# A change to a kernel

A Trainium2 kernel in raw Bass. Each change is traced through the code before it is run; then its result is given, and at the end why.

## The inputs

From the reference program:

~~~python
kernel_name = 'mk_perceiver_d1_seqx_r8_22f2fb'
~~~

The reference program's inputs, by name, type and shape:

~~~text
x: float32 [4, 128, 128]
ctx_1024: float32 [4, 2048, 128]
mask_Bx1xSxS2_if1: int32 [4, 1, 128, 2048]
L0_xattn_Wq: float32 [128, 128]
L0_xattn_bq: float32 [128]
L0_xattn_Wk: float32 [128, 128]
L0_xattn_bk: float32 [128]
L0_xattn_Wv: float32 [128, 128]
L0_xattn_bv: float32 [128]
L0_xattn_Wo: float32 [128, 128]
L0_xattn_bo: float32 [128]
L0_attn_wq: float32 [128, 128]
L0_attn_bq: float32 [128]
L0_attn_wk: float32 [128, 128]
L0_attn_bk: float32 [128]
L0_attn_wv: float32 [128, 128]
L0_attn_bv: float32 [128]
L0_ffn_W_exp: float32 [128, 512]
L0_ffn_b_exp: float32 [512]
L0_ffn_up_weights: float32 [9, 256, 2, 2]
L0_ffn_up_bias: float32 [512]
L0_ffn_down_weights: float32 [9, 256, 2, 2]
L0_ffn_W_con: float32 [512, 128]
L0_ffn_b_con: float32 [128]
L0_ffn_down_bias: float32 [128]
~~~

## The kernel

This version passes the check below. Parts that the changes do not touch are left out, as marked.

~~~python
from contextlib import ExitStack
import concourse.bass as bass
from concourse import mybir
F32 = mybir.dt.float32
BF16 = mybir.dt.bfloat16
I32 = mybir.dt.int32
ALU = mybir.AluOpType
ACT = mybir.ActivationFunctionType
AX = mybir.AxisListType
EPS = 1e-5
ROW = (0, 8, 16, 24, 35, 43)
MAX_ROW = 32
# ... lines 13 to 17 left out
def perceiver_block(nc, x, ctxT_in, mask, w_q, w_k, w_v, w_o, a_wqT, a_wkT, a_wvT, w_exp, b_exp, w_up, w_block, w_row,
                    up_bias, w_down, w_conT, bias_cols, bias_rows, out, q_scratch, k_scratch, q_full, row_scratch):
    B, S, D = x.shape
    KEYS = ctxT_in.shape[2]
    H, DK = 16, 8
    KT = KEYS // 128
    PAIRS = H // 2
    QUADS = H // 4
    G = B * QUADS
    CHUNKS = KEYS // 512
    WAVES = G * CHUNKS
    HID = w_exp.shape[1]
    HB = HID // 128
    STAGES = w_up.shape[0]
    MROWS = 3
    assert S == 128 and D == 128 and CHUNKS == 4 and HB == 4
    with ExitStack() as es:
        def sb(name, shape, dt=F32):
            return es.enter_context(nc.sbuf_tensor(name, shape, dt))
        def psum(name, shape):
            return es.enter_context(nc.psum_tensor(name, shape, F32))
        def sem(name):
            return es.enter_context(nc.semaphore(name))
        x_sb = sb("x_sb", [128, B, D])
        xo_sb = sb("xo_sb", [128, B, D])
# ... lines 43 to 48 stand in the diff
        qrest = sb("qrest", [128, B * S])
# ... lines 50 to 56 stand in the diff
        rows = sb("rows", [128, 4, D])
        out_bias = sb("out_bias", [128, D])
        wq_sb, wk_sb, wv_sb, wo_sb = (sb(n, [128, D]) for n in ("wq_sb", "wk_sb", "wv_sb", "wo_sb"))
        aq_sb, ak_sb, av_sb = (sb(n, [128, D]) for n in ("aq_sb", "ak_sb", "av_sb"))
        ctxT = sb("ctxT", [128, KEYS])
        kparts = sb("kparts", [128, 3, KEYS], BF16)
        krest = sb("krest", [128, 2, 512])
        kstack = sb("kstack", [128, 2, PAIRS, KEYS], BF16)
        qstack = sb("qstack", [128, PAIRS, B * S], BF16)
# ... lines 66 to 95 left out
        stage_w = sb("stage_w", [128, 2, 2 * HID])
# ... lines 97 to 103 left out
        row_w = sb("row_w", [BLOCK, STAGES - INNER, 2 * BLOCKS])
# ... lines 105 to 113 left out
        mask_sb = kstack[:, 0, :, :].rearrange("p a k -> p (a k)").bitcast(I32).rearrange("p (b k) -> p b k", b=B)
        g_mem = kstack[:].rearrange("p a b k -> p (a b k)").bitcast(F32)
        g_kT, g_keep, g_drop, g_s, g_pT, g_v, g_mask = (g_mem[:, KEYS * i:KEYS * i + KEYS] for i in range(7))
# ... lines 117 to 119 left out
        ps_c = psum("ps_c", [128, 2, 2, 512])
        ps_o = psum("ps_o", [128, 512])
        ps_m = psum("ps_m", [128, 512])
        in_x, in_x1, in_wq, in_wk, in_wv, in_rows, in_tail = map(sem, ("in_x", "in_x1", "in_wq", "in_wk", "in_wv", "in_rows", "in_tail"))
        in_ctx = [sem(f"in_ctx{c}") for c in range(CHUNKS)]
        in_ffn, in_row, row_out = sem("in_ffn"), sem("in_row"), sem("row_out")
        in_stage = [sem("in_stage0"), sem("in_stage1")]
        q_out = [sem("q_out0"), sem("q_out1")]
        q_in = [sem("q_in0"), sem("q_in1")]
        k_out_first = [sem("k_out_first0"), sem("k_out_first1")]
# ... lines 130 to 136 stand in the diff
        act = sem("act_chain")
        stage_done = sem("stage_done")
        consts = sem("consts")
        var_ready, rstd_ready, xn_ready, xnT_ps, xnT_ready, q_ps, qf_ready, q_split = map(
            sem, ("var_ready", "rstd_ready", "xn_ready", "xnT_ps", "xnT_ready", "q_ps", "qf_ready", "q_split"))
        k_ps, k1_ready, krest_ready, k2_ready, k3_ready, v_ps, v_ready, vt_ones = map(
            sem, ("k_ps", "k1_ready", "krest_ready", "k2_ready", "k3_ready", "v_ps", "v_ready", "vt_ones"))
        a_ps, a_max, pv_done = map(sem, ("a_ps", "a_max", "pv_done"))
        b_ps = [sem("b_ps0"), sem("b_ps1")]
        p_ready = [sem("p_ready0"), sem("p_ready1")]
        negmax_ready, mparts_ready, m_ps, m_ready = map(sem, ("negmax_ready", "mparts_ready", "m_ps", "m_ready"))
        oT_ready, o_ps, osum_ready, att_ready = map(sem, ("oT_ready", "o_ps", "osum_ready", "att_ready"))
        tail_ps, tail_sb, t_var, t_rs, x1v_ready, xo_ready, t_xn_ready, s_max_ready = map(
            sem, ("tail_ps", "tail_sb", "t_var", "t_rs", "x1v_ready", "xo_ready", "t_xn_ready", "s_max_ready"))
        up_b_ready, down_ready, out_bias_ready, up_ps, gelu_ready, dn_tps, w_dn_ready, dn_ps, y_ready = map(
            sem, ("up_b_ready", "down_ready", "out_bias_ready", "up_ps", "gelu_ready", "dn_tps", "w_dn_ready", "dn_ps", "y_ready"))
        mask_in = sem("mask_in")
        mask_read, low_ready, low_ps, low_read, flag_ready = map(
            sem, ("mask_read", "low_ready", "low_ps", "low_read", "flag_ready"))
        q_saved, g_in_q, g_in_mask, g_mask_read, g_k_ready, g_qh_ready, g_s_ps, g_max_ready, g_p_ready = map(
            sem, ("q_saved", "g_in_q", "g_in_mask", "g_mask_read", "g_k_ready", "g_qh_ready", "g_s_ps", "g_max_ready", "g_p_ready"))
        g_pT_ps, g_pT_ready, g_o_ps, g_o_read, g_dve = map(
            sem, ("g_pT_ps", "g_pT_ready", "g_o_ps", "g_o_read", "g_dve"))
        def chain_of(eng, s):
            n = [0]
            def link(ins, wait=True):
                n[0] += 1
                ins.then_inc(s, 1)
                if wait:
                    eng.wait_ge(s, n[0])
            return link
        LEAD = 6
        TAIL = ["turn_att", "project", "turn_x1", "qkv", "scores", "turn_p", "self_out", "turn_x2"]
# ... lines 170 to 172 left out
        def shared_task(n, place):
            b, at = divmod(n, CHUNKS * QUADS)
            g, c = divmod(n, CHUNKS)
            if (c, place) == (1, 0) and g >= 1:
                return "out", g - 1, "out", 0
            if (c, place) == (3, 0) and g + 1 < G:
                return "max", g + 1, "max", 0
            if (n, place) == (WAVES - 1, 1):
                return "ffn", 0, "down", 0
            if 1 <= b and b + 1 < B and (at, place) in PREP_AT:
                return ("prep", b + 1) + PREP_AT[at, place]
            if b >= 1 and (at, place) in TAIL_AT:
                return "tail", b - 1, TAIL_AT[at, place], 0
            return None
        def freed_by(task):
            kind, b, what, c = task
# ... lines 189 to 199 left out
        K_BANK = (ps_c[:, 0, 0, :], ps_c[:, 0, 1, :], ps_c[:, 1, 0, :], ps_c[:, 1, 1, :])
        V_BANK = (ps_a[:, 0, :], ps_a[:, 1, :], ps_o[:], ps_m[:])
        K1_BANK = (ps_a[:, 0, :], ps_a[:, 1, :], ps_o[:], ps_m[:])
        V1_BANK = (ps_a[:, 0, :], ps_a[:, 1, :], ps_o[:], ps_m[:])
        order = ([("max", 0, "max", 0)] + [shared_task(n, place) for n in range(WAVES) for place in range(2)]
                 + [("out", G - 1, "out", 0)] + [("tail", B - 1, what, 0) for what in TAIL])
        order = [t for t in order if t]
        before = {order[0]: (v_ready, 2 * CHUNKS)}
        for task, earlier in zip(order[1:], order):
            before[task] = freed_by(earlier)
        G_PREP = [("k", c) for c in range(CHUNKS)] + [("v", c) for c in range(CHUNKS)]
        general = [t for b in range(B, 2 * B) for t in [("prep", b) + p for p in G_PREP] + [("tail", b, what, 0) for what in TAIL]]
        before[general[0]] = (y_ready, B)
        for task, earlier in zip(general[1:], general):
            before[task] = freed_by(earlier)
# ... lines 215 to 221 stand in the diff
        def g_bank(c):
            return ps_c[:, c // 2, c % 2, :]
        PIECES = [("blocks", 0)] + [("stage", n) for n in range(STAGES)] + [("row", 0)] + [("stage", n) for n in range(STAGES, 2 * STAGES)]
        QUOTA = (2, 2, 2, 2, 1, 1, 1, 2, 1, 1, 1, 2, 1, 2, 1, 2)
# ... lines 226 to 230 left out
        def masked(eng):
            eng.wait_ge(flag_ready, 1)
            return eng.If(eng.value_load(flag[:], min_val=0, max_val=1) == 1)
        block = es.enter_context(nc.Block())
        def put_k(eng, b, c0, c1, done):
# ... lines 236 to 244 stand in the diff
        def put_q(eng, i):
            b0, b1 = PHASES[i]
            sl = slice(S * b0, S * b1)
            eng.wait_ge(q_split, 3 * i + 3)
            for s0, parts in ((0, (0, 1)), (3, (2, 3)), (4, (1, 2))):
                n = 3 if s0 == 0 else 1 if s0 == 3 else 2
                eng.dma_start(q_scratch[s0:s0 + n, :, sl].rearrange("s f c -> f s c"),
                              qparts[:, parts[0]:parts[1], sl].broadcast_to([128, n, S * (b1 - b0)])).then_inc(q_out[i], 16)
        def get_q(eng, i):
            b0, b1 = PHASES[i]
            sl = slice(S * b0, S * b1)
            eng.wait_ge(q_out[i], 48)
            for row, n, s0 in Q_LOADS:
# ... lines 258 to 263 stand in the diff
                if b >= 1:
# ... lines 265 to 295 stand in the diff
                get_k(sp, 0, z, 0, CHUNKS, k_in[0][z])
            put_q(sp, 1)
            sp.wait_ge(qf_ready, 2)
            sp.dma_start(q_full, qf[:]).then_inc(q_saved, 16)
# ... lines 300 to 307 stand in the diff
            sp.dma_start(ub_col[:], up_bias).then_inc(in_ffn, 16)
            get_q(sp, 1)
            for dst, src in ((wo_sb, w_o), (aq_sb, a_wqT), (ak_sb, a_wkT), (av_sb, a_wvT)):
                sp.dma_start(dst[:], src).then_inc(in_tail, 16)
            for c in range(CHUNKS):
                put_k(sp, 1, c, c + 1, k_out[1])
            for c in range(CHUNKS):
                load_ctx(2, c)
            sp.wait_ge(k_out[1], 16 * CHUNKS)
            for z in range(QUADS):
                get_k(sp, 1, z, 0, CHUNKS, k_in[1][z])
            for g in range(G):
                b, z = divmod(g, QUADS)
                if 1 <= b < B - 1:
                    if z == 0:
                        for other in range(QUADS):
                            sp.wait_ge(*k_loaded(b - 1, other) if (b, other) != (1, 0) else (k_in_first[1], 96))
                    if z < 2:
# ... lines 326 to 339 stand in the diff
                        for h in range(2):
                            sp.wait_ge(b_ps[h], 2 * CHUNKS * QUADS * b)
                        for other in range(QUADS):
                            get_k(sp, b + 1, other, 0, CHUNKS, k_in[(b + 1) % 2][other])
                    if z >= 2 and b + 2 < B:
                        load_ctx(b + 2, 2 * z - 4)
                        load_ctx(b + 2, 2 * z - 3)
                if g == G - QUADS:
                    for h in range(2):
                        sp.wait_ge(b_ps[h], 2 * CHUNKS * QUADS * (B - 1))
                    for m in range(B):
                        sp.dma_start(mask_sb[:, m, :], mask[m, 0]).then_inc(mask_in, 16)
            def store(turn):
                for b in range(B):
                    sp.wait_ge(y_ready, B * turn + b + 1)
                    sp.dma_start(out[b], y_sb[:, b, :]).then_inc(y_out, 16)
                sp.wait_ge(y_out, 16 * B * (turn + 1))
            store(0)
            with masked(sp):
                sp.dma_start(g_q, q_full).then_inc(g_in_q, 16)
                for b in range(B):
                    for c in range(CHUNKS):
                        load_ctx(B + b, c)
# ... lines 363 to 367 left out
        def _(gp):
            link = chain_of(gp, pool)
            link(nc.gpsimd.memset(ident[:], 0.0))
            link(nc.gpsimd.affine_select(out=ident[:], in_=ident[:], compare_op=ALU.not_equal, fill=1.0, base=0,
# ... lines 372 to 379 stand in the diff
                gp.wait_ge(krest_ready, n + 1)
                sl = slice(512 * c, 512 * c + 512)
                nc.gpsimd.tensor_copy(kparts[:, 1, sl], krest[:, c % 2, :]).then_inc(k2_ready, 1)
            def split_third(b, c):
                n = CHUNKS * b + c
                gp.wait_ge(k2_ready, n + 1)
# ... lines 386 to 388 left out
            def split_max(g):
                i = g % 2
                gp.wait_ge(negmax_ready, g + 1)
                if g >= 2:
# ... lines 393 to 399 stand in the diff
                nc.gpsimd.tensor_tensor(part[:, :, :, MAX_ROW + 2], mrest[:, i, :, :], part[:, :, :, MAX_ROW + 1],
                                        ALU.subtract).then_inc(mparts_ready, 1)
            def power(i):
                gp.wait_ge(t_var, i + 1)
                nc.gpsimd.tensor_tensor(t_rstd[:], t_mom[:, 1:2], neg_half[:, 0:1], ALU.pow).then_inc(t_rs, 1)
# ... lines 405 to 410 stand in the diff
                yr = y[:, turn % 2, :].rearrange("p (n i s) -> p n i s", i=2, s=s)
                shape = [parts, size // (2 * s), 2, s]
                first, second = (yr[:, :, e:e + 1, :].broadcast_to(shape) for e in range(2))
                w0, w1 = (weights[:, :, :, e, :] if by_row else weights[:, :, e, :, :] for e in range(2))
                a, b = bf_a[0:parts, 0:size], bf_b[0:parts, 0:size]
                va, vb = (t.rearrange("p (n i s) -> p n i s", i=2, s=s) for t in (a, b))
                link(nc.gpsimd.tensor_tensor(va, w0, first, ALU.mult), wait=False)
                link(nc.gpsimd.tensor_tensor(vb, w1, second, ALU.mult))
                added = nc.gpsimd.tensor_tensor(y[:, (turn + 1) % 2, :], a, b, ALU.add)
                if done is None:
# ... lines 421 to 426 stand in the diff
                    gp.wait_ge(q_saved, 16)
                    for i in range(INNER):
                        butterfly(2 ** i, True, block_y, i, block_w[:, i, :])
                    gp.dma_start(row_scratch.rearrange("o (p c) -> (o p) c", p=BLOCKS),
                                 block_y[:, INNER % 2, :]).then_inc(row_out, 16)
                elif what == "row":
                    gp.wait_ge(in_row, 16)
                    gp.wait_ge(stage_done, STAGES)
                    for i in range(STAGES - INNER):
                        butterfly(2 ** i, True, row_y, i, row_w[:, i, :])
                    for i in range(HB):
                        link(nc.gpsimd.tensor_copy(up_bcol[BLOCK * i:BLOCK * i + BLOCK, :],
                                                   row_y[:, (STAGES - INNER) % 2, :].rearrange("c (j k) -> c k j", k=4)[:, i, :]))
                    nc.gpsimd.tensor_tensor(up_bcol[:], up_bcol[:], ub_col[:], ALU.add).then_inc(up_b_ready, 1)
                else:
                    gp.wait_ge(in_stage[n % 2], 16 * (n // 2 + 1))
                    if n >= 1:
                        gp.wait_ge(stage_done, n)
                    up = n < STAGES
                    butterfly(2 ** (n if up else 2 * STAGES - 1 - n), up, up_y if up else down_y, n, stage_w[:, n % 2, :], stage_done)
            gp.wait_ge(consts, 2)
            for i, (b0, b1) in enumerate(PHASES):
                gp.wait_ge(var_ready, i + 1)
                nc.gpsimd.tensor_tensor(rstd[:, b0:b1], moments[:, b0:b1, 1], neg_half[:, b0:b1],
                                        ALU.pow).then_inc(rstd_ready, 1)
                if i == 0:
                    for c in range(2):
                        split_third(0, c)
            nc.gpsimd.memset(vt[:, :, :, :, DK:DK + 1], 1.0).then_inc(vt_ones, 1)
# ... lines 456 to 466 stand in the diff
                if b >= 1 and z == 1:
                    power(2 * (b - 1))
                    add_value_bias(b - 1)
                if b >= 1 and z == 3:
# ... lines 471 to 481 left out
                if g == 1:
                    gp.wait_ge(in_rows, 16)
                    gp.wait_ge(in_x, 16)
                    gp.wait_ge(in_x1, 16)
                    nc.gpsimd.tensor_tensor(xo_sb[:], x_sb[:], rows[:, 0:1, :].broadcast_to([128, B, D]), ALU.add).then_inc(xo_ready, 1)
# ... lines 487 to 490 left out
            with masked(gp):
# ... lines 492 to 496 left out
        def _(act_e):
            link = chain_of(act_e, act)
            def take(task, src):
                kind, b, what, c = task
                n = CHUNKS * b + c
                sl = slice(512 * c, 512 * c + 512)
                if what == "max":
                    act_e.wait_ge(m_ps, b + 1)
                    g_b, z = divmod(b, QUADS)
                    for h in range(2):
                        at = 64 * h + MAX_ROW
                        nc.scalar.copy(qstack[at:at + MROWS, 2 * z:2 * z + 2, S * g_b:S * g_b + S],
                                       src[at:at + MROWS, 0:128].bitcast(BF16).rearrange("m (e s) -> m e s", e=2)).then_inc(m_ready, 1)
                elif what == "k" and b >= B:
                    act_e.wait_ge(k_ps, n + 1)
                    nc.scalar.activation(g_kT[:, sl], src, ACT.Identity, bias=cols[:, 1:2]).then_inc(g_k_ready, 1)
                elif what == "v" and b >= B:
                    act_e.wait_ge(v_ps, n + 1)
                    nc.scalar.copy(g_v[:, sl], src).then_inc(v_ready, 1)
                elif what == "k":
                    act_e.wait_ge(k_ps, n + 1)
                    if b == 0:
                        act_e.wait_ge(in_wk, 32)
                    elif b == 1:
                        for s in k_out_first:
                            act_e.wait_ge(s, 16)
                    else:
                        act_e.wait_ge(k_out[b - 1], 16 * CHUNKS)
                    nc.scalar.activation(kparts[:, 0, sl], src, ACT.Identity, bias=cols[:, 1:2]).then_inc(k1_ready, 1)
                elif what == "v":
                    act_e.wait_ge(v_ps, n + 1)
                    if b >= 2:
                        act_e.wait_ge(pv_done, CHUNKS * QUADS * (b - 1))
                    nc.scalar.copy(vt[:, b % 2, 4 * c:4 * c + 4, :, 0:DK],
                                   src.rearrange("p (t h d) -> p t h d", t=4, h=H)).then_inc(v_ready, 1)
                elif kind == "tail":
                    if what in ("project", "self_out"):
                        return
                    act_e.wait_ge(tail_ps, len(TAIL) * b + TAIL.index(what) + 1)
                    if what == "turn_att":
                        nc.scalar.activation(attT[:], src[:, 0:S], ACT.Identity, bias=cols[:, 2:3]).then_inc(tail_sb, 1)
                    elif what == "turn_x1":
                        nc.scalar.copy(t_xnT[:], src[:, 0:S]).then_inc(tail_sb, 1)
                    elif what == "qkv":
                        link(nc.scalar.activation(s_qT[:], src[:, 0:S], ACT.Identity, bias=abq_s[:], scale=float(D) ** -0.5), wait=False)
                        link(nc.scalar.activation(s_kT[:], src[:, S:2 * S], ACT.Identity, bias=cols[:, 4:5]), wait=False)
                        nc.scalar.copy(s_v[:], src[:, 2 * S:2 * S + D]).then_inc(tail_sb, 1)
                    elif what == "scores":
                        act_e.wait_ge(s_max_ready, b + 1)
                        nc.scalar.activation(s_p[:], src[:, 0:S], ACT.Exp, bias=s_negmax[:],
                                             accum_out=s_sum[:]).then_inc(tail_sb, 1)
                    elif what == "turn_p":
                        nc.scalar.copy(s_pT[:], src[:, 0:S]).then_inc(tail_sb, 1)
                    elif what == "turn_x2":
                        nc.scalar.copy(f_xnT[:, S * (b % B):S * (b % B) + S], src[:, 0:S]).then_inc(tail_sb, 1)
            def exp_half(n, e, h):
                act_e.wait_ge(b_ps[h], 2 * n + e + 1)
                if n >= 2 and (e, h) == (0, 1):
                    act_e.wait_ge(pv_done, n - 1)
                nc.scalar.activation(probs[:, n % 2, e, h, :], ps_a[:, h, :], ACT.Exp).then_inc(p_ready[h], 1)
            def take_outputs(g):
                act_e.wait_ge(pv_done, CHUNKS * (g + 1))
                if g >= 2:
                    act_e.wait_ge(o_ps, g - 1)
                nc.scalar.copy(oT[:, g % 2, :], ps_o[:, 0:S]).then_inc(oT_ready, 1)
            def take_xn(i):
# ... lines 563 to 577 stand in the diff
            take_xn(1)
            for c in range(2, CHUNKS):
                take(("prep", 0, "v", c), V_BANK[c])
            for c in range(CHUNKS):
                take(("prep", 1, "k", c), K1_BANK[c])
            for c in range(CHUNKS):
                take(("prep", 1, "v", c), V1_BANK[c])
            take(("max", 0, "max", 0), ps_m[:])
            for n in range(WAVES):
# ... lines 587 to 603 stand in the diff
                for what in TAIL:
                    take(("tail", b, what, 0), ps_m[:])
            def hidden(turn, i):
                b0, b1 = FFN_PHASES[i]
                sl = slice(S * b0, S * b1)
                act_e.wait_ge(up_b_ready, 1)
                for j in range(HB):
                    act_e.wait_ge(up_ps, HB * (2 * turn + i) + j + 1)
                    nc.scalar.activation(f_h[:, j, sl], UP_BANK[j][:, sl], ACT.Gelu,
                                         bias=up_bcol[:, j:j + 1]).then_inc(gelu_ready, 1)
            def last_tail(turn):
                for what in TAIL:
                    if what == "self_out":
                        hidden(turn, 0)
                    take(("tail", B * turn + B - 1, what, 0), ps_m[:])
                hidden(turn, 1)
            last_tail(0)
            with masked(act_e):
                act_e.wait_ge(y_out, 16 * B)
                for b in range(B):
                    for what, c in G_PREP:
                        take(("prep", B + b, what, c), ps_m[:])
                    with act_e.Fori(0, H) as h:
                        n = h + H * b + 1
                        act_e.wait_ge(g_max_ready, n)
                        nc.scalar.activation(g_s, g_s, ACT.Exp, bias=g_negmax, accum_out=g_sum).then_inc(g_p_ready, 1)
                        act_e.wait_ge(g_pT_ps, n)
# ... lines 631 to 633 left out
                    if b < B - 1:
                        tail(B + b)
                last_tail(1)
        @block.vector
        def _(ve):
# ... lines 639 to 650 left out
            def wave_max(m, e):
                g, c = divmod(m, CHUNKS)
                ve.wait_ge(a_ps, 4 * m + 2 * e + 2)
                nc.vector.tensor_reduce(smax[:, g % 2, e, :, c:c + 1], ps_c[:, e, :, :], AX.X, ALU.max).then_inc(a_max, 1)
            def row_max(g):
                ve.wait_ge(a_max, 2 * CHUNKS * (g + 1))
# ... lines 657 to 660 left out
            def take_sums(g):
                ve.wait_ge(o_ps, g + 1)
                b, z = divmod(g, QUADS)
                src = ps_m[:, 0:128].rearrange("q (j d) -> q j d", j=4)[:, :, 0:DK + 1]
                nc.vector.tensor_copy(osum[:, b % 2, 4 * z:4 * z + 4, :], src).then_inc(osum_ready, 1)
            def normalise(b):
                if b < B:
                    ve.wait_ge(osum_ready, QUADS * (b + 1))
                if b >= 1:
                    ve.wait_ge(tail_ps, len(TAIL) * (b - 1) + 1)
                i = b % 2
                link(nc.vector.reciprocal(rsum[:, i, :], osum[:, i, :, DK]))
                nc.vector.tensor_tensor(att[:].rearrange("q (h d) -> q h d", h=H), osum[:, i, :, 0:DK],
                                        rsum[:, i, :].unsqueeze(2).broadcast_to([128, H, DK]),
                                        ALU.mult).then_inc(att_ready, 1)
            def take(task, src):
                kind, b, what, c = task
                if what == "k" and b < B:
                    split_rest(b, c, src)
                    return
                if kind != "tail" or what not in ("project", "scores", "self_out"):
                    return
                if what == "self_out":
                    ve.wait_ge(tail_sb, len(TAIL) * b + TAIL.index("scores") + 1)
                    link(nc.vector.reciprocal(s_rsum[:], s_sum[:]))
                    ve.wait_ge(x1v_ready, b + 1)
                ve.wait_ge(tail_ps, len(TAIL) * b + TAIL.index(what) + 1)
                if what == "project":
                    if b == 0:
                        ve.wait_ge(xo_ready, 1)
                    if b >= 1:
                        ve.wait_ge(x1v_ready, b)
                    nc.vector.tensor_tensor(x1[:], src[:, 0:D], xo_sb[:, b % B, :], ALU.add).then_inc(tail_sb, 1)
                    ve.wait_ge(tail_sb, len(TAIL) * b + TAIL.index(what) + 1)
                    tail_stats(x1[:])
                elif what == "scores":
                    nc.vector.tensor_reduce(s_negmax[:], src[:, 0:S], AX.X, ALU.max, negate=True).then_inc(s_max_ready, 1)
                elif what == "self_out":
                    nc.vector.scalar_tensor_tensor(out=x2[:, b % B, :], in0=src[:, 0:D], scalar=s_rsum[:], in1=x1v[:],
                                                   op0=ALU.mult, op1=ALU.add).then_inc(tail_sb, 1)
                    ve.wait_ge(tail_sb, len(TAIL) * b + TAIL.index(what) + 1)
                    tail_stats(x2[:, b % B, :])
# ... lines 703 to 706 left out
            def tail_norm(b, second):
                ve.wait_ge(t_rs, 2 * b + second + 1)
                nc.vector.tensor_scalar(t_xn[:], x2[:, b % B, :] if second else x1[:], t_mom[:, 0:1], t_rstd[:],
                                        ALU.subtract, ALU.mult).then_inc(t_xn_ready, 1)
# ... lines 711 to 722 left out
            def split_q(i):
                b0, b1 = PHASES[i]
                sl = slice(S * b0, S * b1)
                ve.wait_ge(q_ps, i + 1)
                nc.vector.tensor_scalar(qf[:, sl], ps_m[:, sl], cols[:, 0:1], float(DK) ** -0.5, ALU.add, ALU.mult).then_inc(qf_ready, 1)
# ... lines 728 to 734 left out
            def stats_x(i):
                b0, b1 = PHASES[i]
# ... lines 737 to 741 left out
                nc.vector.tensor_scalar_add(moments[:, b0:b1, 1], moments[:, b0:b1, 1], EPS).then_inc(var_ready, 1)
            def norm_x(i):
                b0, b1 = PHASES[i]
                ve.wait_ge(rstd_ready, i + 1)
# ... lines 746 to 751 stand in the diff
            split_rest(0, 0, K_BANK[0])
            split_second(0)
            split_q(0)
            for c in range(1, CHUNKS):
# ... lines 756 to 765 left out
                wave_max(m, 1)
                if m == CHUNKS - 1:
                    row_max(0)
            for n in range(WAVES):
# ... lines 770 to 793 stand in the diff
            nc.vector.tensor_copy(xnT[:], ps_m[:]).then_inc(w_dn_ready, 1)
            take_sums(G - 1)
            normalise(B - 1)
            def tail(b):
                for what in TAIL:
                    if what in ("turn_x1", "turn_x2"):
                        tail_norm(b, what == "turn_x2")
                    take(("tail", b, what, 0), ps_m[:])
# ... lines 802 to 805 left out
            def result(turn):
                if turn == 0:
                    ve.wait_ge(out_bias_ready, 1)
                link(nc.vector.tensor_tensor(x2b[:], x2[:], out_bias[:].unsqueeze(1).broadcast_to([128, B, D]), ALU.add))
                for b in range(B):
                    ve.wait_ge(dn_ps, B * turn + b + 1)
                    nc.vector.tensor_tensor(y_sb[:, b, :], DOWN_BANK[b][:, 0:D], x2b[:, b, :], ALU.add).then_inc(y_ready, 1)
            tail(B - 1)
            result(0)
            with masked(ve):
# ... lines 816 to 818 left out
                for b in range(B):
# ... lines 820 to 824 left out
                    with ve.Fori(0, H) as h:
# ... lines 826 to 839 left out
                        nc.vector.tensor_copy(sums[:, bass.ds(h, 1), 0:DK], ps_m[:, 0:DK].unsqueeze(1)).then_inc(g_o_read, 1)
                        nc.vector.tensor_copy(sums[:, bass.ds(h, 1), DK:DK + 1], g_sum.unsqueeze(1)).then_inc(g_o_read, 1)
# ... lines 842 to 846 left out
        def _(pe):
            def put(task, dst):
# ... lines 849 to 858 left out
                elif what == "down":
                    pe.wait_ge(stage_done, 2 * STAGES)
# ... lines 861 to 863 left out
                elif what == "k":
                    pe.wait_ge(in_ctx[c], 16 * (b + 1))
                    pe.wait_ge(in_wk, 32)
                    nc.tensor.matmul(dst, wk_sb[:], ctxT[:, 512 * c:512 * c + 512], start=True, stop=True).then_inc(k_ps, 1)
                elif what == "v":
                    pe.wait_ge(in_ctx[c], 16 * (b + 1))
                    pe.wait_ge(in_wv, 16)
                    for t in range(4):
                        key = 512 * c + 128 * t
                        ins = nc.tensor.matmul(dst[:, 128 * t:128 * t + 128], ctxT[:, key:key + 128], wv_sb[:],
                                               start=True, stop=True)
                    ins.then_inc(v_ps, 1)
                elif what == "turn_att":
                    pe.wait_ge(att_ready, b + 1)
                    nc.tensor.transpose(dst[:, 0:S], att[:], ident[:]).then_inc(tail_ps, 1)
                elif what == "project":
                    pe.wait_ge(in_tail, 64)
                    nc.tensor.matmul(dst[:, 0:D], attT[:], wo_sb[:], start=True, stop=True).then_inc(tail_ps, 1)
                elif what in ("turn_x1", "turn_x2"):
                    pe.wait_ge(t_xn_ready, 2 * b + 1 + (what == "turn_x2"))
                    nc.tensor.transpose(dst[:, 0:S], t_xn[:], ident[:]).then_inc(tail_ps, 1)
                elif what == "qkv":
# ... lines 886 to 888 left out
                elif what == "scores":
                    nc.tensor.matmul(dst[:, 0:S], s_qT[:], s_kT[:], start=True, stop=True).then_inc(tail_ps, 1)
                elif what == "turn_p":
                    nc.tensor.transpose(dst[:, 0:S], s_p[:], ident[:]).then_inc(tail_ps, 1)
                elif what == "self_out":
                    nc.tensor.matmul(dst[:, 0:D], s_pT[:], s_v[:], start=True, stop=True).then_inc(tail_ps, 1)
            def put_shared(task):
                pe.wait_ge(*before[task])
                if task[0] == "tail" and task[2] != TAIL[0]:
                    pe.wait_ge(tail_sb, len(TAIL) * task[1] + TAIL.index(task[2]))
                put(task, ps_m[:])
            def by_query(m, e, h):
                g, c = divmod(m, CHUNKS)
                b, z = divmod(g, QUADS)
                p = 2 * z + e
                if (e, h) == (0, 0):
# ... lines 905 to 917 stand in the diff
                nc.tensor.matmul(ps_c[:, e, h, :], qstack[at, p, S * b:S * b + S],
                                 kstack[at, b % 2, p, 512 * c:512 * c + 512], start=True, stop=True).then_inc(a_ps, 1)
            def by_key(n, e, h):
                g, c = divmod(n, CHUNKS)
                b, z = divmod(g, QUADS)
# ... lines 923 to 928 stand in the diff
                for t in range(4):
                    key = 512 * c + 128 * t
                    ins = nc.tensor.matmul(ps_a[:, h, 128 * t:128 * t + 128], kstack[at, b % 2, p, key:key + 128],
                                           qstack[at, p, S * b:S * b + S], start=True, stop=True)
                ins.then_inc(b_ps[h], 1)
            def outputs(n):
                g, c = divmod(n, CHUNKS)
                b, z = divmod(g, QUADS)
# ... lines 937 to 951 left out
            def turn_xn(i):
                for b in range(*PHASES[i]):
# ... lines 954 to 956 left out
            def project_q(i):
                sl = slice(S * PHASES[i][0], S * PHASES[i][1])
                pe.wait_ge(xnT_ready, i + 1)
                nc.tensor.matmul(ps_m[:, sl], wq_sb[:], xnT[:, sl], start=True, stop=True).then_inc(q_ps, 1)
            def keep_clock(n, dst):
                for i in range(n):
                    nc.tensor.transpose(dst.bitcast(BF16), identb[:], identb[:])
            pe.wait_ge(consts, 1)
            keep_clock(WARM, ps_a[:, 0, 0:64])
# ... lines 966 to 991 left out
            for n in range(WAVES):
                m = n + LEAD
                for e in range(2):
                    if m < WAVES:
                        by_query(m, e, 0)
                    by_key(n, e, 1)
# ... lines 998 to 1003 stand in the diff
                    outputs(n - 1)
                if shared_task(n, 1):
                    put_shared(shared_task(n, 1))
            outputs(WAVES - 1)
            put_shared(("out", G - 1, "out", 0))
            def tail(b):
                for what in TAIL:
                    put_shared(("tail", b, what, 0))
            def up(turn, i, j):
                b0, b1 = FFN_PHASES[i]
                pe.wait_ge(tail_sb, len(TAIL) * (B * turn + b1))
                if (turn, i) == (0, 0):
                    pe.wait_ge(a_max, 2 * WAVES)
                nc.tensor.matmul(UP_BANK[j][:, S * b0:S * b1], up_y[:, STAGES % 2, 128 * j:128 * j + 128],
                                 f_xnT[:, S * b0:S * b1], start=True, stop=True).then_inc(up_ps, 1)
            def down(turn, b):
                i = int(b == B - 1)
                pe.wait_ge(gelu_ready, HB * (2 * turn + i + 1))
                if (turn, b) == (0, 0):
# ... lines 1023 to 1028 left out
            def last_tail(turn):
                for what in TAIL:
                    put_shared(("tail", B * turn + B - 1, what, 0))
                    for j in {"turn_att": (0,), "project": (1, 2, 3)}.get(what, ()):
                        up(turn, 0, j)
                    if (turn, what) == (0, "turn_x1"):
                        pe.wait_ge(low_ready, 1)
                        nc.tensor.transpose(ps_o[0:1, 0:128], mask_low[:], ident[:]).then_inc(low_ps, 1)
                    if turn == 0 and what not in ("turn_att", "project", "turn_x2"):
# ... lines 1038 to 1043 left out
                pe.wait_ge(tail_sb, len(TAIL) * (B * turn + B))
# ... lines 1045 to 1072 left out
def kernel(**inputs):
# ... lines 1074 to 1080 left out
    heads, dk = 16, 8
    perm = np.arange(heads * dk).reshape(heads, dk).T.reshape(-1)
    w_up = arr("L0_ffn_up_weights")
    stages = len(w_up)
    w_up = w_up.reshape(stages, -1)
# ... lines 1086 to 1117 left out
~~~

## The check

Each version is built for the chip and then run in the instruction-level simulator with its race detector on. The run must end, and the outputs must be finite and agree with the reference within bounds. A version can fail by a data race, a semaphore race, a deadlock, NaN or inf, wrong values, a read of memory that it has not written, or a refusal by the build. The simulator fills memory that was never written with NaN and refuses most reads of bytes that still belong to an earlier tile. The race detector takes semaphore waits and drains, with what follows from them, as order. Queue order serves between TensorE's matmuls and transposes, except in the row-tile case below; on another engine it does not order a compute instruction's write after an earlier compute instruction's read, whatever the distance. It also counts as data races, when nothing orders them, two engines on one PSUM bank and 32-partition quadrant, reads included; two matmuls from different row tiles of one tiling mode into one bank and quadrant; and two Pool instructions in which different Q7 cores both read or both write the same 16 partitions, the cores being counted from each operand's start partition. A wait on an engine's compute instruction covers its earlier compute instructions. Most reads of SBUF or PSUM bytes last written under another tensor's name are refused, padding included.

## Change 1, to the kernel above

~~~diff
--- before.py
+++ after.py
@@ -43,6 +43,7 @@
         xn = sb("xn", [128, B, D])
         stats = sb("stats", [128, B, 6])
         neg_half = sb("neg_half", [128, B])
+        table_row = sb("table_row", [128, 1])
         moments = sb("moments", [128, B, 2])
         xnT = sb("xnT", [128, B * S])
         qf = sb("qf", [128, B * S])
@@ -50,7 +51,7 @@
         qparts = sb("qparts", [128, 3, B * S], BF16)
         ident = sb("ident", [128, 128])
         identb = sb("identb", [128, 128], BF16)
-        fill = sb("fill", [MROWS, 2, 256])
+        ones_rows = sb("ones_rows", [MROWS, KEYS // 2])
         cols = sb("cols", [128, 5])
         abq_s = sb("abq_s", [128, 1])
         rstd = sb("rstd", [128, B])
@@ -130,7 +131,8 @@
         k_out = [sem(f"k_out{b}") for b in range(B)]
         k_in_first = [sem("k_in_first0"), sem("k_in_first1")]
         k_in = [[sem(f"k_in{i}{z}") for z in range(QUADS)] for i in range(2)]
-        fill_in = sem("fill_in")
+        fill_in, ones_ready = sem("fill_in"), sem("ones_ready")
+        zeros_ready = [sem("zeros_ready0"), sem("zeros_ready1")]
         y_out = sem("y_out")
         dve = sem("dve_chain")
         pool = sem("pool_chain")
@@ -215,7 +217,7 @@
         def k_loaded(b, z):
             return k_in[b % 2][z], 96 * (b // 2 + ((b % 2, z) != (0, 0)))
         PHASES = ((0, 1), (1, B))
-        WARM, KEEP = 16, 8
+        WARM, KEEP = 24, 8
         UP_BANK = (ps_c[:, 0, 0, :], ps_c[:, 0, 1, :], ps_c[:, 1, 0, :], ps_c[:, 1, 1, :])
         DOWN_BANK = (ps_a[:, 0, :], ps_a[:, 1, :], ps_o[:], ps_m[:])
         FFN_PHASES = ((0, B - 1), (B - 1, B))
@@ -236,9 +238,9 @@
             eng.wait_ge(k3_ready, CHUNKS * b + c1)
             eng.dma_start(k_scratch[b % 2, :, :, 512 * c0:512 * c1].rearrange("i f k -> f i k"),
                           kparts[:, :, 512 * c0:512 * c1]).then_inc(done, 16)
-        def get_k(eng, b, z, c0, c1, done):
+        def get_k(eng, b, z, c0, c1, done, heads=(0, 1)):
             for row, n, parts in K_LOADS:
-                for h in range(2):
+                for h in heads:
                     src = k_scratch[b % 2, 0:parts, :, 512 * c0:512 * c1].rearrange("i (d z e h) k -> (i d) z e h k", d=DK, z=QUADS, e=2)
                     eng.dma_start(kstack[64 * h + row:64 * h + row + n, b % 2, 2 * z:2 * z + 2, 512 * c0:512 * c1],
                                   src[:, z, :, h, :]).then_inc(done, 16)
@@ -258,6 +260,10 @@
                 for h in range(2):
                     src = q_scratch[s0:s0 + n // DK, :, sl].rearrange("s (d p h) c -> (s d) p h c", d=DK, h=2)
                     eng.dma_start(qstack[64 * h + row:64 * h + row + n, :, sl], src[:, :, h, :]).then_inc(q_in[i], 16)
+        def no_max(eng, i):
+            for h in range(2):
+                at = 64 * h + MAX_ROW
+                eng.memset(qstack[at:at + MROWS, :, S * PHASES[i][0]:S * PHASES[i][1]], 0.0).then_inc(zeros_ready[i], 1)
         @block.sync
         def _(sp):
             def load_ctx(b, c):
@@ -265,31 +271,23 @@
                     sp.wait_ge(v_ps, CHUNKS * (b - 1) + c + 1)
                     sp.wait_ge(k_ps, CHUNKS * (b - 1) + c + 1)
                 sp.dma_start(ctxT[:, 512 * c:512 * c + 512], ctxT_in[b % B, :, 512 * c:512 * c + 512]).then_inc(in_ctx[c], 16)
-            def load_stage(n):
-                src = w_up[n] if n < STAGES else w_down[2 * STAGES - 1 - n]
-                if n >= 2:
-                    sp.wait_ge(stage_done, n - 1)
-                sp.dma_start(stage_w[:, n % 2, :], src.partition_broadcast(128)).then_inc(in_stage[n % 2], 16)
             sp.dma_start(x_sb[:, 0, :], x[0]).then_inc(in_x, 16)
+            load_ctx(0, 0)
             sp.dma_start(wq_sb[:], w_q).then_inc(in_wq, 16)
             for c in range(1, CHUNKS):
                 load_ctx(0, c)
             sp.dma_start(wv_sb[:], w_v).then_inc(in_wv, 16)
             sp.dma_start(x_sb[:, 1:B, :], x[1:B].rearrange("b s d -> s b d")).then_inc(in_x1, 16)
-            sp.wait_ge(consts, 4)
-            for h in range(2):
-                sp.dma_start(kstack[64 * h + MAX_ROW:64 * h + MAX_ROW + MROWS, :, :, :].rearrange("m a p k -> m (a p k)").bitcast(F32)
-                             .rearrange("m (n c) -> m n c", c=256),
-                             fill[:, 0:1, :].broadcast_to([MROWS, PAIRS * KEYS // 256, 256])).then_inc(fill_in, 16)
-                sp.dma_start(qstack[64 * h + MAX_ROW:64 * h + MAX_ROW + MROWS, :, :].rearrange("m p c -> m (p c)").bitcast(F32)
-                             .rearrange("m (n c) -> m n c", c=256),
-                             fill[:, 1:2, :].broadcast_to([MROWS, PAIRS * B * S // 512, 256])).then_inc(fill_in, 16)
             put_q(sp, 0)
             put_k(sp, 0, 0, 2, k_out_first[0])
             sp.wait_ge(k_out_first[0], 16)
-            get_k(sp, 0, 0, 0, 2, k_in_first[0])
+            get_k(sp, 0, 0, 0, 2, k_in_first[0], (0,))
             sp.wait_ge(k_out_first[1], 16)
             get_k(sp, 0, 0, 2, 4, k_in_first[1])
+            sp.wait_ge(ones_ready, 1)
+            for h in range(2):
+                sp.dma_start(kstack[64 * h + MAX_ROW:64 * h + MAX_ROW + MROWS, :, :, :].rearrange("m a p k -> m (a p) k").bitcast(F32),
+                             ones_rows[:].unsqueeze(1).broadcast_to([MROWS, 2 * PAIRS, KEYS // 2])).then_inc(fill_in, 16)
             for c in range(CHUNKS):
                 load_ctx(1, c)
             for z in range(1, QUADS):
@@ -300,8 +298,6 @@
             sp.dma_start(block_y[:, 0, :], b_exp.rearrange("o (p c) -> (o p) c", p=BLOCKS)).then_inc(in_ffn, 16)
             sp.dma_start(block_w[:], w_block).then_inc(in_ffn, 16)
             sp.dma_start(up_y[:, 0, :], w_exp).then_inc(in_ffn, 16)
-            load_stage(0)
-            load_stage(1)
             sp.dma_start(rows[:].rearrange("p r d -> p (r d)"), bias_rows.partition_broadcast(128)).then_inc(in_rows, 16)
             sp.dma_start(down_y[:, STAGES % 2, :], w_conT).then_inc(in_ffn, 16)
             sp.dma_start(row_w[:], w_row).then_inc(in_ffn, 16)
@@ -326,14 +322,10 @@
                         put_k(sp, b + 1, 2 * z, 2 * z + 1, k_out[b + 1])
                         put_k(sp, b + 1, 2 * z + 1, 2 * z + 2, k_out[b + 1])
                 for what, n in pieces_of[g]:
-                    if what == "row":
-                        continue
                     if what == "blocks":
                         sp.wait_ge(row_out, 16)
                         sp.dma_start(row_y[:, 0, :], row_scratch.rearrange("o (p c) -> c (o p)", c=BLOCK),
                                      allow_slow_non_contiguous=True).then_inc(in_row, 16)
-                    elif n + 2 < 2 * STAGES:
-                        load_stage(n + 2)
                 if 1 <= b < B - 1:
                     if z == 1:
                         sp.wait_ge(k_out[b + 1], 16 * CHUNKS)
@@ -372,8 +364,6 @@
                                          pattern=[[-1, 128]], channel_multiplier=1))
             nc.gpsimd.tensor_copy(identb[:], ident[:]).then_inc(consts, 1)
             nc.gpsimd.memset(neg_half[:], -0.5).then_inc(consts, 1)
-            nc.gpsimd.memset(fill[:, 0, :], 1.0019378662109375).then_inc(consts, 1)
-            nc.gpsimd.memset(fill[:, 1, :], 0.0).then_inc(consts, 1)
             nc.gpsimd.memset(mparts[:], 0.0).then_inc(consts, 1)
             def split_second(b, c):
                 n = CHUNKS * b + c
@@ -393,7 +383,7 @@
                     gp.wait_ge(m_ps, g - 1)
                 part = mparts[:, i, :, :].rearrange("q e (h c) -> q e h c", h=2)
                 if g == 0:
-                    gp.wait_ge(consts, 5)
+                    gp.wait_ge(consts, 3)
                 link(nc.gpsimd.tensor_copy(part[:, :, :, MAX_ROW], negmax[:, i, :, :]))
                 link(nc.gpsimd.tensor_tensor(mrest[:, i, :, :], negmax[:, i, :, :], part[:, :, :, MAX_ROW], ALU.subtract))
                 link(nc.gpsimd.tensor_copy(part[:, :, :, MAX_ROW + 1], mrest[:, i, :, :]))
@@ -405,6 +395,9 @@
             def add_value_bias(b):
                 gp.wait_ge(in_rows, 16)
                 nc.gpsimd.tensor_tensor(x1v[:], x1[:], rows[:, 1, :], ALU.add).then_inc(x1v_ready, 1)
+            def load_stage(n):
+                src = w_up[n] if n < STAGES else w_down[2 * STAGES - 1 - n]
+                gp.dma_start(stage_w[:, n % 2, :], src.partition_broadcast(128)).then_inc(in_stage[n % 2], 16)
             def butterfly(s, by_row, y, turn, weights, done=None):
                 weights = weights.rearrange("p (n s i j) -> p n i j s", s=s, i=2, j=2)
                 parts, _, size = y.shape
@@ -421,6 +414,8 @@
                     link(added)
                 else:
                     added.then_inc(done, 1)
+                    if turn + 2 < 2 * STAGES:
+                        load_stage(turn + 2)
             def piece(what, n):
                 if what == "blocks":
                     gp.wait_ge(in_ffn, 96)
@@ -456,11 +451,15 @@
             for c in range(2, CHUNKS):
                 split_third(0, c)
             put_k(gp, 0, 2, 4, k_out_first[1])
+            nc.gpsimd.memset(ones_rows[:], 1.0019378662109375).then_inc(ones_ready, 1)
+            no_max(nc.gpsimd, 1)
             for c in range(CHUNKS):
-                if c == 2:
+                if c == 3:
                     split_max(0)
                 split_second(1, c)
                 split_third(1, c)
+            load_stage(0)
+            load_stage(1)
             for g in range(G):
                 b, z = divmod(g, QUADS)
                 thirds = 1 <= b < B - 1 and z < 2
@@ -563,15 +562,18 @@
                 b0, b1 = PHASES[i]
                 act_e.wait_ge(xnT_ps, i + 1)
                 nc.scalar.copy(xnT[:, S * b0:S * b1], ps_o[:, S * b0:S * b1]).then_inc(xnT_ready, 1)
-            act_e.dma_start(ctxT[:, 0:512], ctxT_in[0, :, 0:512]).then_inc(in_ctx[0], 16)
             act_e.dma_start(wk_sb[:], w_k).then_inc(in_wk, 16)
             act_e.dma_start(cols[:], bias_cols).then_inc(in_wk, 16)
+            act_e.wait_ge(consts, 2)
+            nc.scalar.activation(table_row[:], neg_half[:, 0:1], ACT.Exp)
             take(("prep", 0, "k", 0), K_BANK[0])
             take_xn(0)
             for c in range(1, CHUNKS):
                 take(("prep", 0, "k", c), K_BANK[c])
             link(nc.scalar.mul(abq_s[:], cols[:, 3:4], float(D) ** -0.5))
             get_q(act_e, 0)
+            act_e.wait_ge(k_out_first[0], 16)
+            get_k(act_e, 0, 0, 0, 2, k_in_first[0], (1,))
             act_e.wait_ge(vt_ones, 1)
             for c in range(2):
                 take(("prep", 0, "v", c), V_BANK[c])
@@ -587,17 +589,14 @@
                 g, c = divmod(n, CHUNKS)
                 if c == 1 and g >= 1:
                     take_outputs(g - 1)
+                ended, between = (shared_task(n - 1, 1) if n else None), shared_task(n, 0)
+                if ended:
+                    take(ended, ps_m[:])
                 exp_half(n, 0, 1)
-                done = shared_task(n - 1, 1) if n else None
-                if done and done[2] not in ("scores", "down"):
-                    take(done, ps_m[:])
                 exp_half(n, 0, 0)
-                if done and done[2] == "scores":
-                    take(done, ps_m[:])
+                if between and between[0] != "out":
+                    take(between, ps_m[:])
                 exp_half(n, 1, 1)
-                done = shared_task(n, 0)
-                if done and done[0] != "out":
-                    take(done, ps_m[:])
                 exp_half(n, 1, 0)
             take_outputs(G - 1)
             def tail(b):
@@ -746,6 +745,7 @@
                 for b in range(b0, b1):
                     nc.vector.tensor_scalar(xn[:, b, :], x_sb[:, b, :], moments[:, b, 0:1], rstd[:, b:b + 1],
                                             ALU.subtract, ALU.mult).then_inc(xn_ready, 1)
+            no_max(nc.vector, 0)
             stats_x(0)
             norm_x(0)
             ve.wait_ge(in_wk, 32)
@@ -770,24 +770,26 @@
                 g, c = divmod(n, CHUNKS)
                 b, z = divmod(g, QUADS)
                 ahead = n + LEAD < WAVES
-                done, now = (shared_task(n - 1, 1) if n else None), shared_task(n, 0)
+                between, ended = shared_task(n, 0), shared_task(n, 1)
+                earlier = shared_task(n - 1, 1) if n else None
+                if earlier and earlier[2] == "k":
+                    take(earlier, ps_m[:])
+                if b >= 1 and n % 16 in (5, 13):
+                    tail_norm(b - 1, n % 16 == 13)
+                if between and between[0] == "out":
+                    take_sums(between[1])
+                    if between[1] % QUADS == QUADS - 1:
+                        normalise(between[1] // QUADS)
                 if ahead:
                     wave_max(n + LEAD, 0)
-                if done and done[2] != "k":
-                    take(done, ps_m[:])
-                if b >= 1 and n % 16 in (5, 13):
-                    tail_norm(b - 1, n % 16 == 13)
-                if now and now[0] == "out":
-                    take_sums(now[1])
-                    if now[1] % QUADS == QUADS - 1:
-                        normalise(now[1] // QUADS)
+                if between and between[2] == "k":
+                    take(between, ps_m[:])
+                if ended and ended[0] == "tail":
+                    take(ended, ps_m[:])
                 if ahead:
                     wave_max(n + LEAD, 1)
                     if (n + LEAD) % CHUNKS == CHUNKS - 1:
                         row_max((n + LEAD) // CHUNKS)
-                for task in (done, now):
-                    if task and task[2] == "k":
-                        take(task, ps_m[:])
                 if n >= WAVES - B:
                     search_mask(n - (WAVES - B))
             ve.wait_ge(dn_tps, 1)
@@ -905,13 +907,14 @@
                     if g == 0:
                         if c == 0:
                             pe.wait_ge(q_in[0], 64)
-                            pe.wait_ge(fill_in, 64)
+                            pe.wait_ge(zeros_ready[0], 2)
                         if c % 2 == 0:
                             pe.wait_ge(k_in_first[c // 2], 96)
                     elif c == 0:
                         pe.wait_ge(*k_loaded(b, z))
                         if (b, z) == (1, 0):
                             pe.wait_ge(q_in[1], 64)
+                            pe.wait_ge(zeros_ready[1], 2)
                 if m >= 1 and h == 0:
                     pe.wait_ge(a_max, 2 * (m - 1) + e + 1)
                 at = slice(64 * h, 64 * h + ROWS)
@@ -923,6 +926,8 @@
                 p = 2 * z + e
                 if c == 0:
                     pe.wait_ge(m_ready, 2 * (g + 1))
+                    if g == 0:
+                        pe.wait_ge(fill_in, 32)
                 if 2 * n + e >= 1:
                     pe.wait_ge(p_ready[h], 2 * n + e)
                 at = slice(64 * h, 64 * h + ROWS)
@@ -998,6 +1003,9 @@
                     if m < WAVES:
                         by_query(m, e, 1)
                     by_key(n, e, 0)
+                    if m >= WAVES + 1:
+                        pe.wait_ge(a_max, 2 * WAVES)
+                        keep_clock(3, ps_c[:, 0, 0, 0:64])
                     if e == 0 and shared_task(n, 0):
                         put_shared(shared_task(n, 0))
                 if n >= 1:
~~~

### Trace

1. Hunks in order.
 - New SBUF `table_row` [128,1]; `fill` becomes `ones_rows` [3, 1024] fp32.
 - New semaphores `ones_ready`, `zeros_ready[0..1]`. `WARM` 16→24.
 - `get_k` gains `heads`; new `no_max` memsets qstack rows 64h+32..34.
 - sync: `load_ctx(0, 0)` added; `load_stage` and the early kstack/qstack fills removed. `get_k` for chunks 0-1 is now h=0 only. The kstack fill moves after both first `get_k`, and `fill_in` totals 32.
 - gpsimd: fill memsets removed, `consts` total now 3; `load_stage` issued from Pool; `ones_rows` memset and `no_max(…, 1)`; `split_max(0)` at c == 3.
 - ACT: ctx load removed, dummy Exp, h=1 `get_k`, reordered wave loop.
 - DVE: `no_max(nc.vector, 0)`, reordered wave loop.
 - PE: the `fill_in` wait leaves `by_query` for `by_key`; `zeros_ready` waits; `keep_clock` late.

2. Constants. 1.0019378662109375 in fp32 is 0x3F803F80, two bf16 ones. The destination `"m a p k -> m (a p) k"` bitcast to F32 is [3, 16, 1024]; the source is broadcast to [3, 2·8, 1024]. Sizes agree. `sp.wait_ge(ones_ready, 1)` precedes the DMA, so the source is written. Two DMAs at 16 give 32, matching `fill_in, 32`.

3. `consts`: increments now come from `identb`, `neg_half` and `mparts`, three in all. `gp.wait_ge(consts, 3)` matches. The dummy Exp waits for 2, which covers `neg_half`; it reads [128,1] and writes `table_row`, which no printed line reads. Closed.

4. Is `k_in_first[0]` still 96? `K_LOADS` has three entries, since six DMAs made 96. sync issues three for h=0 and ACT three for h=1, 3·16+3·16 = 96. Each side first waits for `k_out_first[0]` at 16. The only printed waits on it are for the full 96. ACT's wait needs `k3_ready` 2, which comes from the Pool thirds for chunks 0-1 after ACT's K takes, and those precede it. No cycle.

5. `load_stage` on Pool. Does load n+2 overwrite weights still being read? In `butterfly` turn n, the mults read `stage_w[:, n%2]`; the second `link` waits on `pool`, and a wait on an engine's compute instruction covers its earlier compute instructions. The final add reads `bf_a`/`bf_b` only. `load_stage(turn + 2)` is issued after that. For n=0 the slot 0 load is number 2, and piece 2 waits for 16·2 on `in_stage[0]`. The wait for 16 at n=0 precedes the issue of load 2, so no increments mix. The last load is turn 2·STAGES−3 issuing 2·STAGES−1. Closed.

6. qstack zeros. `no_max(nc.vector, 0)` writes partitions 32-34 and 96-98, columns 0..S−1; Pool writes the rest of the columns. The q loads go to rows described by `ROW` (0, 8, 16, 24, 35, 43), which skip 32-34. PE waits for `zeros_ready[0]` at 2 at m=0 and `zeros_ready[1]` at 2 for (b,z)=(1,0). ACT's max copy into these rows follows `m_ps`, which follows the scores through `a_max`, so it follows the zeros. Closed.

7. kstack rows 32-34. Who writes them before the first PE read? The only printed writer is the moved `sp.dma_start(kstack[64 * h + MAX_ROW:…` with `.then_inc(fill_in, 16)`. In the `by_query` hunk, `pe.wait_ge(fill_in, 64)` is deleted. What remains for m=0 is `q_in[0]` 64, `zeros_ready[0]` 2 and `k_in_first[0]` 96; for c=2, `k_in_first[1]` 96.
 The matmul then reads `kstack[at, b % 2, p, 512 * c:512 * c + 512]` with `at = slice(64 * h, 64 * h + ROWS)`. `ROWS` is defined in left-out lines, but the same `ROWS` slice serves `by_key`, which has to take in the max rows 32-34, and the 8-row groups at 35 and 43 run to row 50. So the range covers 32-34.

8. Is the fill ordered before that read by some other route? `fill_in` is waited on only in `by_key`, at c == 0 and g == 0. `by_query` leads by `LEAD = 6`: in the wave loop n=0 already issues m=6, so queries m=0..5 stand before it and precede the `by_key(0,0,…)` wait, apart from any placement in left-out lines. Even if `by_key(0,0,0)` came before query 5, query 0 precedes it by data: `by_key` at g=0 first waits for `m_ready` 2, whose max needs `row_max(0)`, which needs `a_max` 8, that is, queries m=0..3 complete. So at least queries 0..3 are always before the fill wait.
 Could completion of a later sync DMA order it? After the fill sync issues `load_ctx(1, c)`, and PE's batch-1 K prep waits on `in_ctx`. The Trainium skill's DMA page says completion is not FIFO per issuing engine, and none of query 0's printed waits is on batch 1's `in_ctx`. Sync's loads counted by `k_in_first` are issued before the fill, and ACT's three do not wait for it. No route exists.

9. Could zeros in qstack make the read harmless? Numerically 0 times a finite stale value is 0, but 0·NaN is NaN, and the simulator fills unwritten bytes with NaN. The fill is issued only after `k_out_first[1]` reaches 16, while query 0 needs only `k_in_first[0]`, so the NaN read is possible, depending on timing and on the left-out PE prologue. The race is independent of timing: a DMA writes bytes that PE reads with nothing between them.

10. Do the loaded rows perhaps cover 32-34? Six groups of 8 rows at `ROW` leave exactly 32-34, `MROWS = 3`. A K load over them would also have clashed with the fill. Not covered.

11. ACT/DVE wave reorder. DVE takes `ended` (n,1) before `wave_max(n+6,1)`. PE puts (n,1) after `by_query(m,1,1)`, which needs `a_max` only for wave m−1. No cycle. ACT taking (n−1,1) before `exp_half(n,0,1)` waits on a put PE makes in iteration n−1, needing `p_ready` of earlier waves only. For "scores" it needs `s_max_ready`, which DVE gives in iteration n−1. `TAIL_AT` is left out, so place parity of tail tasks is not settled here.

12. Late `keep_clock`: `a_max` 2·WAVES is reached by DVE at n = WAVES−7, while PE first asks at n = WAVES−5. It writes bank `ps_c[:,0,0]` after its last reader. `split_max(0)` at c == 3 is only later; its input comes from `row_max(0)`. Neither adds a fault in the printed lines.

13. Weighing: the single solid fault is the unordered access to kstack partitions 32-34 and 96-98, DMA fill against `by_query` for group 0. It holds on every schedule; a NaN from unwritten bytes is its possible companion, depending on when the fill lands. The forecast is a data race, with NaN or an unwritten read as the nearest alternative.

Verdict before the run: it fails with a data race (chance of passing: 4 in 100).

### Result

The version failed with a data race.

~~~text
RaceCondition: Single-core race (core 0)
WRITE(kstack) without proper synchronization with prior op READ(kstack) which is PE instruction #51, but this WRITE is only synchronized with PE instructions through #30. The current op is SDMA packets on HWDGE queue of SP (qSPDynamicHW) engines 0,1,2 (#21 on engine 0).
Prior Instruction I-3001 :  PE Matmult wait:S[k_in_first0]>=96 out=[dt.float32@ps_c_set:[[2048, 128], [1, 512]]] in=[dt.bfloat16@kstack_set:[[32768, 51], [1, 512]], dt.bfloat16@qstack_set:[[4096, 51], [1, 128]]] start_tensor_calc=True stop_tensor_calc=True tile_size=(64, 128) tile_position=(0, 0)  update:S[a_ps]++1
Current Instruction I-78 :  SP DMACopy wait:S[ones_ready]>=1 out=[dt.float32@kstack_set+524288:[[16384, 3], [1024, 16], [1, 1024]]] in=[dt.float32@ones_rows_set:[[1024, 3], [0, 16], [1, 1024]]] queue=qSPDynamicHW mode=Copy oob_is_err=True cce_op=AluOpType.bypass single_packet=False ant_dge_precooked=False  update:S[fill_in]+=16
~~~

## Trying a fix

Steps 7 and 8 found it: I-3001 is a 51-row `by_query` read behind `k_in_first0` at 96, and I-78 is SP's fill of three rows, synchronized with PE only through #30. The repair must put `fill_in` at 32 before query 0, where the deleted wait stood.

~~~diff
--- before.py
+++ after.py
@@ -909,4 +909,5 @@
                             pe.wait_ge(q_in[0], 64)
                             pe.wait_ge(zeros_ready[0], 2)
+                            pe.wait_ge(fill_in, 32)
                         if c % 2 == 0:
                             pe.wait_ge(k_in_first[c // 2], 96)
@@ -927,6 +928,4 @@
                 if c == 0:
                     pe.wait_ge(m_ready, 2 * (g + 1))
-                    if g == 0:
-                        pe.wait_ge(fill_in, 32)
                 if 2 * n + e >= 1:
                     pe.wait_ge(p_ready[h], 2 * n + e)
~~~

Both fill DMAs, 16 each, now land before any query reads kstack; every later query and key matmul follows on PE, so the wait in `by_key` is not needed. The fill rests on `k_out_first[1]` and `ones_ready`, and in the printed lines neither needs a query. A deadlock through the left-out prologue is unlikely, because query 2 already needs `k_in_first[1]`. A second fault hidden in the reordered wave loops is the larger risk. Chance of passing: 86 in 100.

The patched version failed with a data race.

~~~text
RaceCondition: Serialization hazard (Pool instruction with Q7 core 0 writing SBUF partitions 32-47 then Pool instruction with Q7 core 2 writing SBUF partitions 32-47): the earlier instruction is Pool instruction #20 and engine Pool is only synchronized with Pool instructions through #19 when the current instruction issues; two Q7 cores both reading, or both writing, the same 16 SBUF partitions at the same time can corrupt data and hang the Pool engine (seen on trn2 hardware). Make the Pool engine wait for the earlier instruction's completion before it issues the current one.
Earlier instruction:
I-390 :  PL Memset out=[dt.bfloat16@qstack_set+131200:[[4096, 3], [512, 8], [1, 384]]] mode=Const constant=0  update:S[zeros_ready1]++1
Current instruction:
[cut]
~~~

### A second try, on top of the first

The kstack race is gone; a second fault that it hid now shows. I-390 is Pool's first memset of `no_max(nc.gpsimd, 1)`: offset 131200 is 32·4096+128, so row 32, column S. Counted from that start partition, core 0 writes the three rows in 32-47. The current instruction is cut; it is likely `split_second(1, 0)`, whose `kparts` copy is printed with all partitions, so its core 2 writes 32-47. It waits only for `krest_ready`, and Pool is synchronized through #19, one short of I-390. The h=1 memset repeats the slip: core 0 writes rows in 96-111, where the copy uses core 6. The two memsets share core 0 on separate rows, and `put_k` waits for `k3_ready` 4 before them. The repair needs Pool to wait for both `zeros_ready[1]` increments before the loop, which covers every later Pool instruction.

~~~diff
--- before.py
+++ after.py
@@ -454,4 +454,5 @@
             nc.gpsimd.memset(ones_rows[:], 1.0019378662109375).then_inc(ones_ready, 1)
             no_max(nc.gpsimd, 1)
+            gp.wait_ge(zeros_ready[1], 2)
             for c in range(CHUNKS):
                 if c == 3:
~~~

`no_max` increments `zeros_ready[1]` twice, both times from Pool memsets that wait for nothing outside Pool, so the new wait must end and brings no cycle. It orders both memsets before all later Pool instructions. The earlier Pool writes are already waited for in `put_k`, and `ones_rows` starts at partition 0. What remains is a further hidden fault in the reordered wave loops or in the Pool-issued stage loads, which looks unlikely. Chance of passing: 84 in 100.

The patched version passed the check.

The run confirms both waits; the patched version was not run on a chip. The patch cures both faults. The `fill_in` wait orders more than the race requires: queries 0 and 1 now wait for the whole fill that SP issues behind `k_out_first[1]` and both its first `get_k` calls, though group 0 reads only pairs 0 and 1 of slot 0. A smaller fill of those pairs, issued earlier, would serve group 0, with the rest waited for before group 1. Naming `split_second(1, 0)` stays a likely reading: the message is cut before the current instruction, and the name comes from the order of the printed code.

## Why change 1 failed

Two rules decide the case, both from the check. A DMA write and a PE read are ordered only by semaphore waits and drains, with what follows from them. `pe.wait_ge(fill_in, 64)` in `by_query` gave that order before the change.

Two Pool instructions in which different Q7 cores both read or both write the same 16 partitions need an order from semaphore waits or drains between them, the cores being counted from each operand's start partition. Before the change the qstack zeros came by DMA from `fill`, so no Pool compute instruction started at partition 32 or 96 to write them. `no_max(nc.gpsimd, 1)` brought such writes in with no wait behind them.

On a chip the kstack disorder is real, but qstack holds zeros in those rows then, so a finite stale value adds nothing. Only a stale NaN or inf would spoil scores, and what SBUF holds there is not shown. The hazard between the Q7 cores is real on trn2 as well.

The trace in hindsight. Steps 7 and 8 decided the first fault: the `fill_in` wait left `by_query`, and `by_key` comes after queries 0 to 3. The message's 51 partitions confirm the `ROWS` range that step 7 inferred from a left-out definition.

Step 6 is false where it ends "Closed." It followed the zeros to PE and to ACT's copy, but not to the next Pool instruction, and the first try left the same gap. The patched version adds `gp.wait_ge(zeros_ready[1], 2)`. Step 13 carries the miss on where it calls the kstack access the single solid fault.

The NaN doubt of step 9 was not what the runs reported. Step 11 left the tail placement open on the left-out `TAIL_AT`; the pass of the patched version found no fault there.

To carry over. When a constant fill is issued later and its wait moves to another consumer, find the first matmul whose partition range covers the filled rows, and check that the wait, or another order that follows from waits, stands before it, even if the other operand is zero there. When a fill moves onto Pool, count the Q7 cores from its start partition and from those of the neighbouring Pool instructions too. Where different cores both read or both write the same 16 partitions, Pool itself must make an explicit drain, or wait for the earlier instruction or for something ordered after it; a wait that only another engine makes does not part them.
